# A change to a kernel

A Trainium2 kernel in raw Bass. Each change is traced through the code before it is run; then its result is given, and at the end why.

## The kernel

This version passes the check below. Parts that the changes do not touch are left out, as marked.

~~~python
import concourse.bass as bass
from concourse import mybir
from contextlib import ExitStack
B, D, HW = 16, 64, 256
HALF = B // 2
G = HALF
T = 2 * HW
HID, NODES, NE = 128, 64, 9
NODE = {"A": (0, 32), "B": (32, 48), "C": (48, 64)}
EDGES = [("A", "B"), ("B", "A"), ("A", "C"), ("C", "A"), ("B", "C"), ("C", "B"), ("A", "A"), ("B", "B"), ("C", "C")]
INNER, ST = 128, 16
BLK = INNER // ST
# ... lines 13 to 18 stand in the diff
EPS = 1e-5
R, _at = {}, 0
for _name, _n in (("b1", EXP * KC), ("bl", NE), ("b_in", 2), ("b_conv", 1), ("b_dt", 1),
                  ("b_out", 1), ("b2", EXP), ("cb2", 1), ("ln_g", EXP), ("ln_b", EXP)):
    R[_name] = _at
    _at += _n
# ... lines 25 to 38 stand in the diff
    return v.broadcast_to([*v.shape[:axis], n, *v.shape[axis + 1:]])
def build(nc, x, cW1, cb1, Wl, bl, Wr, Wf, bf, cW2, cb2, W_in, b_in, W_conv, b_conv, A_log, W_bc, b_bc,
# ... lines 41 to 44 left out
    AX = mybir.AxisListType.X
    dt_dram = nc.dram_tensor("dt_scratch", (2, BLK, NBLK, T), fp32, kind="Internal").ap()
    u_dram = nc.dram_tensor("u_scratch", (2, BLK, NBLK, T), fp32, kind="Internal").ap()
    ctx = ExitStack()
    with ctx:
        def sb(name, shape, dt=fp32):
            return ctx.enter_context(nc.sbuf_tensor(name, shape, dt))
        S = {n: ctx.enter_context(nc.semaphore(n)) for n in SEMS}
        def since(eng, name, count):
            if count <= 0:
                return
            eng.wait_ge(S[name], count)
        def so_far(g, ahead):
            return min(g + ahead, G)
# ... lines 59 to 69 left out
        ident = sb("ident", [128, 128])
# ... lines 71 to 73 left out
        gsel = sb("gsel", [128, NBLK])
        mask8 = sb("mask8", [128, BLK])
# ... lines 76 to 81 stand in the diff
        cols = sb("cols", [128, NROWS])
        bbc = sb("bbc", [2, ST])
        bbx = sb("bbx", [2, ST, BLK])
# ... lines 85 to 94 stand in the diff
        Aexp = sb("Aexp", [128, NBLK])
        Wbcs = sb("Wbcs", [128, 2 * ST])
        Wrep = sb("Wrep", [128, 2, ST, BLK])
        Wdts = sb("Wdts", [128, INNER])
        Wouts = sb("Wouts", [128, D])
        Wrt = sb("Wrt", [128, 2, EXP])
        brs = sb("brs", [128, EXP])
        W1H = sb("W1H", [128, EXP, FH], f32r)
        W1L = sb("W1L", [128, EXP, FH], f32r)
        W2s = sb("W2s", [128, EXP, KC, D])
# ... lines 105 to 112 stand in the diff
        rl = sb("rl", [128, T])
        u = rl
        dts = sb("dts", [128, 2, T])
# ... lines 116 to 122 stand in the diff
        sq2 = sb("sq2s", [128, HW])
        rs2 = sb("rs2s", [128, HW])
        rqs = sb("rqs", [128, HW])
        tns = sb("tns", [128, HW])
        xnt2 = sb("xnt2", [64, T])
# ... lines 128 to 133 stand in the diff
        hb = sb("hb", [128, 4, T])
        mes = sb("mes", [128, 4, HW])
# ... lines 136 to 150 left out
        Wrs_raw, at = within(buf0, 0, [NE, 2, HID])
        Wls, at = within(buf0, at, [NE, 2, HID])
        hT, at = within(buf0, at, [2, B, NODES])
        Wrsum, at = within(buf1, 0, [3, 2, HID])
        rT, at = within(buf1, at, [B, NODES])
        selWf, at = within(buf1[0:32], at, [EXP, 2, 64])
        Wfs, at = within(buf1, at, [HW])
        bfs, at = within(buf1, at, [HW])
        Wcv, at = within(buf1, at, [INNER])
        Asel, at = within(buf1, at, [ST, BLK])
        cb1s, at = within(buf1, at, [NODES])
        cW1bd, at = within(buf1, at, [2 * NODES])
        rows, at = within(buf1[0:NROWS], at, [128])
        assert at <= NBLK * T
        P = ctx.enter_context(nc.psum_tensor("P", [128, 8, 512], fp32))
        BB = 2
        XD, XA, XB, XC, YS = 3, 4, 5, 6, 7
        v = nc.vector
        a_ = nc.scalar
        pe = nc.tensor
        gp = nc.gpsimd
        def node_edges(t):
            return [i for i, (_, d) in enumerate(EDGES) if d == t]
        xv = x.rearrange("(h b) d l w -> h d b (l w)", h=2)
# ... lines 175 to 181 stand in the diff
            sp_.wait_ge(S["u"], g + 1)
            sp_.dma_start(u_dram[p].rearrange("e j t -> j e t"), u[:, :]).then_inc(S["u_out"], 16)
            if g == 0:
                sp_.wait_ge(S["res_ready"], 4)
            for c in range(CHUNKS):
# ... lines 187 to 193 stand in the diff
        def sp_out(sp_, g, p):
            sp_.wait_ge(S["acc"], EXP * (g + 1))
# ... lines 196 to 198 left out
        def _(sp_):
# ... lines 200 to 242 left out
            sp_out(sp_, G - 1, 1)
            sp_.wait_ge(S["out_sem"], 32 * G)
        def step_input(eng, by, g, p):
# ... lines 246 to 256 stand in the diff
            if n == 0:
                eng.wait_ge(S["cs"], g + 1)
            at = (SLOTS * g + n) % RING
            gp.tensor_tensor(hs[:, at, :, :], hs[:, at, :, :],
                             rep(Cs[:, p, :], 1, 2), ALU.mult).then_inc(S["cm"], 1)
        def pool_acc(eng, g, p, e):
# ... lines 263 to 265 left out
                prev = t1[:, p, :]
            else:
# ... lines 268 to 273 stand in the diff
            gp.memset(ident[:, :], 0.0).then_inc(S["k_zero"], 1)
            gp.memset(avg_m[:, :], 0.0).then_inc(S["k_zero"], 1)
            gp.memset(cW2bd[:, :], 0.0).then_inc(S["k_zero"], 1)
            gp.memset(Wrt[:, :, :], 0.0).then_inc(S["k_zero"], 1)
            gp.memset(pair_m[:, :], 0.5).then_inc(S["k_zero"], 1)
            gp.memset(gsel[:, :], 1.0).then_inc(S["k_zero"], 1)
            gp.memset(selWf[:, :, :, :], 0.0).then_inc(S["k_zero"], 1)
            gp.memset(selS[:, :, :], 0.0).then_inc(S["k_zero"], 1)
            eng.wait_ge(S["k_zero"], 8)
            for h in range(2):
                gp.memset(avg_m[64 * h:64 * h + 64, 64 * h:64 * h + 64], 1.0 / D).then_inc(S["k_misc"], 1)
            eng.wait_ge(S["k_misc"], 2)
            gp.affine_select(out=ident[:, :], in_=ident[:, :], compare_op=ALU.not_equal, fill=1.0, base=0,
                             pattern=[[-1, 128]], channel_multiplier=1).then_inc(S["k_ident"], 1)
# ... lines 288 to 297 left out
            gp.affine_select(out=gsel[:, :], in_=gsel[:, :], compare_op=ALU.is_ge, fill=0.0, base=BLK - 1,
                             pattern=[[BLK, NBLK]], channel_multiplier=-1).then_inc(S["k_sel"], 1)
            gp.affine_select(out=selWf[:, :, :, :], in_=selWf[:, :, :, :], compare_op=ALU.not_equal, fill=1.0, base=-EXP,
                             pattern=[[-1, EXP], [-2 * EXP, 2], [0, 64]], channel_multiplier=1).then_inc(S["k_sel"], 1)
# ... lines 302 to 311 stand in the diff
                gp.tensor_tensor(Wrsum[:, ti], Wrs_raw[:, e0], Wrs_raw[:, e1], ALU.add).then_inc(S["wrs_ready"], 1)
            eng.wait_ge(S["wrs_ready"], 3)
            for ti, t in enumerate("ABC"):
                gp.tensor_tensor(Wrsum[:, ti], Wrsum[:, ti], Wrs_raw[:, node_edges(t)[2]], ALU.add).then_inc(S["wrs_ready"], 1)
            eng.wait_ge(S["ld_ffn"], 32)
            eng.wait_ge(S["cols_ev"], 1)
            gp.tensor_tensor(W1g[:, :, :], W1r[:, :, :], rep(cols[:, R["ln_g"]:R["ln_g"] + EXP], 2, FH),
# ... lines 319 to 324 stand in the diff
                q = 1 - p
                def weighted(lo):
                    if prev is not None:
                        for e in range(lo, lo + 2):
                            pool_acc(eng, prev, q, e)
                pool_slot(eng, i, p, 0)
                if nxt is not None:
# ... lines 332 to 353 stand in the diff
            eng.wait_ge(S["cen1"], g + 1)
            since(eng, "var1", g)
# ... lines 356 to 362 stand in the diff
        def act_siluz(eng, g):
            eng.wait_ge(S["z_mm"], g + 1)
            since(eng, "c_rep_mm", g - 1)
# ... lines 366 to 376 left out
        def act_softplus(eng, g):
            eng.wait_ge(S["sp_abs"], g + 1)
            a_.activation(sp[:, :], sp[:, :], ACT.Exp, scale=-1.0).then_inc(S["sp_exp"], 1)
            eng.wait_ge(S["sp_exp"], g + 1)
            a_.activation(sp[:, :], sp[:, :], ACT.Ln, bias=onet[:, 0:1]).then_inc(S["sp_ln"], 1)
        def act_c(eng, g, p):
# ... lines 383 to 394 stand in the diff
            a_.activation(sq2[:, :], P[:, XB, 0:HW], ACT.Square).then_inc(S["sq2"], 1)
# ... lines 396 to 408 left out
        def act_wt(eng, g):
            eng.wait_ge(S["wtr"], 2 * (g + 1))
            since(eng, "wb_mm", EXP * g)
            a_.activation(wT[:, :], P[0:32, XD, 0:HW], ACT.Copy).then_inc(S["wtc"], 1)
        def act_wb(eng, g, r):
            eng.wait_ge(S["wb_mm"], EXP * g + 2 * r + 2)
            if r == 0:
                since(eng, "me", EXP * g)
            a_.activation(wbs[:, 2 * r:2 * r + 2, :].rearrange("p e f -> p (e f)"), P[:, YS, :], ACT.Copy).then_inc(S["wb"], 1)
# ... lines 418 to 423 left out
        def _(eng):
            for ap, src, sem in ((Wcv[:, :], W_conv, "ld_wssm"), (Als[:, :], A_log, "ld_wssm"), (Wins[0:64, :], W_in, "ld_wssm"),
                                 (Wins[64:128, :], W_in, "ld_wssm"), (Wbcs[:, :], W_bc, "ld_wssm"), (Wdts[:, :], W_dt, "ld_wssm"),
# ... lines 427 to 433 stand in the diff
            a_.activation(grs[:, :], gvar[:, :], ACT.Exp, scale=-0.5).then_inc(S["gn_rs"], 1)
            eng.wait_ge(S["prep1"], 4)
            eng.wait_ge(S["wmt_ev"], 2)
# ... lines 437 to 443 left out
            def body(i, p, nxt, nxt2, prev):
                q = 1 - p
                if nxt2 is not None:
                    act_lnA1(eng, nxt2)
# ... lines 448 to 485 stand in the diff
            act_siluz(eng, 0)
            act_silug(eng, 0)
            a_.preload_act_table_set("natural_log_exp_and_others")
# ... lines 489 to 493 left out
            a_.preload_act_table_set("silu_and_others")
            act_siluz(eng, 1)
            act_silug(eng, 1)
# ... lines 497 to 503 stand in the diff
            act_lnF2(eng, G - 1)
            act_router(eng, G - 1)
# ... lines 506 to 515 stand in the diff
            if n == 0:
                eng.wait_ge(S["b_mm"], g + 1)
            if n % 2 == 0:
                eng.wait_ge(S[f"u_in{c}"], 16 * (g + 1))
            since(eng, "scan", SLOTS * g + n)
# ... lines 521 to 544 stand in the diff
            since(eng, "u_out", 16 * g)
            v.tensor_scalar(rl[:, :], P[:, XA, :], bdt, 0.0, ALU.add, ALU.max).then_inc(S["sp_relu"], 1)
# ... lines 547 to 559 left out
        def dve_xn2(eng, g):
            eng.wait_ge(S["rq"], g + 1)
            since(eng, "xl2", g)
            for h in range(2):
                q = slice(64 * h, 64 * h + 64)
                v.tensor_tensor(xnt2[:, HW * h:HW * h + HW], P[q, XB, 0:HW], rqs[q, :], ALU.mult).then_inc(S["xn2"], 1)
# ... lines 566 to 586 stand in the diff
            eng.wait_ge(S["ms1"], g + 1)
            v.tensor_tensor(rt[:, 4], rt[:, 3], bc(1), ALU.is_equal).then_inc(S["o1"], 1)
            eng.wait_ge(S["o1"], g + 1)
            v.scalar_tensor_tensor(out=rt[:, 5], in0=rt[:, 4], scalar=-2.0, in1=rt[:, 2], op0=ALU.mult, op1=ALU.add).then_inc(S["e2"], 1)
            eng.wait_ge(S["e2"], g + 1)
            v.tensor_reduce(rv[:, 2], rt[:, 5], AX, ALU.max).then_inc(S["m2"], 1)
            eng.wait_ge(S["m2"], g + 1)
            v.tensor_tensor(rt[:, 6], rt[:, 5], bc(2), ALU.is_equal).then_inc(S["s2"], 1)
            v.tensor_scalar(rv[:, 4], rv[:, 2], 1.0, None, ALU.add).then_inc(S["den"], 1)
            eng.wait_ge(S["s2"], g + 1)
            v.tensor_tensor(rt[:, 7], rt[:, 6], rank[:, :, :], ALU.mult).then_inc(S["s2r"], 1)
            eng.wait_ge(S["den"], g + 1)
            v.reciprocal(rv[:, 5], rv[:, 4]).then_inc(S["rden"], 1)
            eng.wait_ge(S["s2r"], g + 1)
# ... lines 601 to 619 stand in the diff
                eng.wait_ge(S["wb"], EXP // 2 * g + e // 2 + 1)
            since(eng, "acc", EXP * g + max(e - 3, 0))
            v.scalar_tensor_tensor(out=mes[:, e % 4, :], in0=P[:, (XC, XD)[e // 2 % 2], HW * (e % 2):HW * (e % 2) + HW],
# ... lines 623 to 625 left out
        def _(eng):
# ... lines 627 to 647 left out
            v.tensor_reduce(mask8[:, :], ident[:, :].rearrange("p (j e) -> p e j", e=BLK), AX, ALU.add).then_inc(S["k_mask"], 1)
            eng.wait_ge(S["ld_wssm"], 160)
            eng.wait_ge(S["k_mask"], 1)
            v.tensor_tensor(Asel[:, :, :], rep(Als[:, :], 2, BLK), rep(mask8[:, :], 1, ST), ALU.mult).then_inc(S["a_selx"], 1)
# ... lines 652 to 661 left out
            v.tensor_copy(bbx[:, :, :], rep(bbc[:, :], 2, BLK)).then_inc(S["bbx"], 1)
# ... lines 663 to 668 left out
            for ti, t in enumerate("ABC"):
                lo, hi = NODE[t]
                v.tensor_scalar(mu[:, ti], mu[:, ti], 1.0 / (hi - lo), None, ALU.mult).then_inc(S["mu_ready"], 1)
            eng.wait_ge(S["prep1"], 4)
            v.tensor_copy(bbcol[:, :], P[:, 7, 208:210]).then_inc(S["bbcol"], 1)
            v.tensor_copy(cols[:, :], P[:, 7, 0:NROWS]).then_inc(S["cols_ev"], 1)
            for h in range(2):
                v.tensor_copy(WmT2[:, h, :], P[:, 7, 128:192]).then_inc(S["wmt_ev"], 1)
            eng.wait_ge(S["cols_ev"], 1)
            for ti, t in enumerate("ABC"):
                e0, e1, e2 = (R["bl"] + i for i in node_edges(t))
                v.tensor_tensor(blsum[:, ti:ti + 1], cols[:, e0:e0 + 1], cols[:, e1:e1 + 1], ALU.add).then_inc(S["bls_ready"], 1)
            eng.wait_ge(S["bls_ready"], 3)
            for ti, t in enumerate("ABC"):
                e2 = R["bl"] + node_edges(t)[2]
# ... lines 684 to 696 stand in the diff
            for i in range(2):
                v.tensor_copy(Wrep[:, i], rep(Wbcs[:, ST * i:ST * i + ST], 2, BLK)).then_inc(S["wbr"], 1)
# ... lines 699 to 703 left out
            for ti, t in enumerate("ABC"):
                lo, hi = NODE[t]
                n = hi - lo
                bank, at = ((4, 0), (5, 0), (5, B * n))[ti]
# ... lines 708 to 711 left out
                v.tensor_copy(selS[:, k, BLK * k:BLK * k + BLK], mask8[:, :]).then_inc(S["k_selu"], 1)
            eng.wait_ge(S["k_sel"], 6)
            v.tensor_copy(selW[:, :, :], selWf[:, :, :, :].rearrange("p e h d -> p e (h d)")).then_inc(S["k_selw"], 1)
# ... lines 715 to 732 left out
            def body(i, p, nxt, nxt2, prev):
# ... lines 734 to 748 left out
                if nxt2 is not None:
# ... lines 750 to 775 stand in the diff
                body(i, i % 2, i + 1 if i + 1 < G else None, i + 2 if i + 2 < G else None, i - 1 if i > 0 else None)
            dve_gate(eng, G - 1)
# ... lines 778 to 782 left out
            for e in range(EXP):
                dve_expert(eng, G - 1, e)
        def pe_sum(eng, g, k):
            eng.wait_ge(S["cm"], SLOTS * g + 2 * k + 2)
            if k == 0:
                since(eng, "yg", g)
                since(eng, "wb", EXP // 2 * min(g, G - 1))
            for q in range(4):
                n = 2 * k + q // 2
                last = pe.matmul(P[32 * q:32 * q + 32, YS, :], selS[:, k, :], hs[:, (SLOTS * g + n) % RING, q % 2, :],
                                 start=(k == 0), stop=(k == 3))
            last.then_inc(S["ysum"], 1)
        def pe_cenA(eng, g, bank=XD):
            since(eng, "me", EXP * (g - 3))
            pe.matmul(P[:, bank, 0:HW], cen_m[:, :], res[:, slice(g * HW, g * HW + HW)], start=True, stop=True).then_inc(S["cen1"], 1)
        def pe_varA(eng, g, bank=XD):
# ... lines 799 to 814 stand in the diff
        def pe_b(eng, g):
            eng.wait_ge(S["xc"], g + 1)
# ... lines 817 to 822 left out
        def pe_po(eng, g):
# ... lines 824 to 826 left out
            for h in range(2):
                last = pe.matmul(P[64 * h:64 * h + 64, XC, 0:HW], Wouts[:, :], ygs[:, HW * h:HW * h + HW], start=True, stop=True)
            last.then_inc(S["po"], 1)
        def pe_cenF(eng, g, p):
            eng.wait_ge(S["t1"], g + 1)
            since(eng, "gl", EXP * KC * g)
            pe.matmul(P[:, XB, 0:HW], cen_m[:, :], t1[:, p, :], start=True, stop=True).then_inc(S["cen2"], 1)
# ... lines 834 to 848 stand in the diff
        def pe_wb(eng, g, r):
            if r == 0:
                eng.wait_ge(S["wtc"], g + 1)
            else:
                eng.wait_ge(S["wb"], EXP // 2 * g + r)
            for e in (2 * r, 2 * r + 1):
                pe.matmul(P[:, YS, HW * (e % 2):HW * (e % 2) + HW], selW[:, e, :], wT[:, :],
                          start=True, stop=True).then_inc(S["wb_mm"], 1)
        def pe_f1(eng, g, r):
            e, k = r // KC, r % KC
# ... lines 859 to 866 stand in the diff
            pe.matmul(P[:, bank, :], W1H[:, e, 128 * k:128 * k + 128], X2[:, :], start=True, stop=False)
            pe.matmul(P[:, bank, :], W1L[:, e, 128 * k:128 * k + 128], X2[:, :], start=False, stop=True).then_inc(S["f1"], 1)
        def pe_f2(eng, g, r):
# ... lines 870 to 878 left out
            for h in range(2):
                last = pe.matmul(P[64 * h:64 * h + 64, (XC, XD)[pair % 2], HW * (e % 2):HW * (e % 2) + HW], W2s[:, e, k, :],
                                 hb[:, r % 4, HW * h:HW * h + HW], start=(k == 0), stop=(k == KC - 1))
            last.then_inc(S["f2"], 1)
        def pe_pair(eng, g, p):
            if p < EXP:
                pe_f1(eng, g, 2 * p)
                pe_f1(eng, g, 2 * p + 1)
            if p > 0:
                pe_f2(eng, g, 2 * p - 2)
# ... lines 889 to 895 stand in the diff
            eng.wait_ge(S["gn_agg"], HALF)
# ... lines 897 to 901 left out
            def features(fh):
                for b in range(HALF):
                    if fh == 0:
                        eng.wait_ge(S["gn_out"], b + 1)
                    last = pe.matmul(P[:, 2 * fh + b // 4, 128 * (b % 4):128 * (b % 4) + 128], gn[:, b, 128 * fh:128 * fh + 128],
# ... lines 907 to 935 left out
            for ti, t in enumerate("ABC"):
                todo = [(i, fh) for i in node_edges(t) for fh in range(2)]
                for n, (i, fh) in enumerate(todo):
                    last = pe.matmul(P[:, 6, B * ti:B * ti + B], Wls[:, i, fh, :], mu[:, "ABC".index(EDGES[i][0]), fh, :],
# ... lines 940 to 942 left out
            def outputs(c):
                eng.wait_ge(S["r_ready"], c // 2 + 1)
                for b in range(2 * c, 2 * c + 2):
                    for h in range(2):
                        last = pe.matmul(P[64 * h:64 * h + 64, c, HW * (b % 2):HW * (b % 2) + HW], rT[:, HALF * h + b, :], Wfs[:, :],
# ... lines 948 to 952 left out
            outputs(0)
# ... lines 954 to 966 stand in the diff
            mixed(3)
            pe_varA(eng, 0, XA)
# ... lines 969 to 978 left out
            for e in range(EXP):
                for k in range(KC):
                    last = pe.matmul(P[:, XB, KC * e + k:KC * e + k + 1], W1r[0:64, e, 128 * k:128 * k + 128],
# ... lines 982 to 984 left out
            pe_projg(eng, 1)
# ... lines 986 to 991 stand in the diff
                    pe_varA(eng, nxt2)
                if prev is not None:
                    pe_po(eng, prev)
                    pe_warm(eng, 2)
# ... lines 996 to 1035 stand in the diff
                    eng.wait_ge(S["k_selw"], 1)
                    eng.wait_ge(S["ld_dup"], 64)
# ... lines 1038 to 1042 left out
            pe_cenF(eng, G - 1, 1)
            pe_warm(eng, 4)
# ... lines 1045 to 1060 stand in the diff
        ('L1_attn_W_in', 'W_in'), ('L1_attn_b_in', 'b_in'), ('L1_attn_W_conv', 'W_conv'), ('L1_attn_b_conv', 'b_conv'),
        ('L1_attn_A_log', 'A_log'), ('L1_attn_W_bc', 'W_bc'), ('L1_attn_b_bc', 'b_bc'), ('L1_attn_W_dt', 'W_dt'),
# ... lines 1063 to 1080 left out
~~~

## The check

Each version is built for the chip and then run in the instruction-level simulator with its race detector on. The run must end, and the outputs must be finite and agree with the reference within bounds. A version can fail by a data race, a semaphore race, a deadlock, NaN or inf, wrong values, a read of memory that it has not written, or a refusal by the build. The simulator fills memory that was never written with NaN and refuses most reads of bytes that still belong to an earlier tile.

## Change 1, to the kernel above

~~~diff
--- before.py
+++ after.py
@@ -13,6 +13,8 @@
 NBLK = INNER // BLK
 SLOTS = NBLK // 2
 CHUNKS = 4
+BY_PE = (12, 13, 14, 15)
+EXP_ORDER = (0, 1, 2, 3, 4, 5, 6, 7, 8, 12, 9, 10, 13, 11, 14, 15)
 EXP, FH = 8, 256
 KC = FH // 128
 NROWS = EXP * KC + NE + 2 + 1 + 1 + 1 + EXP + 1 + EXP + EXP
@@ -25,14 +27,14 @@
 assert _at == NROWS
 SEMS = """ld_x0 ld_x1 ld_rows ld_wgn ld_wr ld_wl ld_wf ld_wssm ld_ffn ld_dup
 gn_stat gn_agg gn_avg gn_dev gn_dsq gn_var gn_ln gn_rs gn_out
-k_zero k_ident k_sel k_misc k_selu k_selw k_mask k_cw1 bbx bbcol
+k_zero k_ident k_sel k_misc k_selu k_seld k_selw k_mask k_cw1 bbx bbcol
 ht_mm ht_ev mu_ready wrs_ready o_mm c_mm bls_ready c_ev r_add r_ready out_mm out_ev y_mm res_ready
-prep1 cols_ev wmt_ev a_exp a_neg a_selx prep2 wz_hi wz_lo bz b1c wbr ffn_g ffn_h ffn_l
-cen1 sq1 var1 ln1 rs1 xn1 xh1 xl1 z_mm g_mm xc sg
-dtz_mm b_mm c_rep_mm sp_abs sp_exp sp_ln sp_relu cs dt u dt_out u_out dt_in0 dt_in1 dt_in2 dt_in3 u_in0 u_in1 u_in2 u_in3 col0 aexp
+prep1 cols_ev wmt_ev a_exp a_neg a_selx prep2 wz bz b1c wbr ffn_g ffn_h ffn_l
+cen1 sq1 var1 ln1 rs1 xn1 z_mm g_mm xc sg
+dtz_mm b_mm c_rep_mm sp_abs sp_exp sp_ln sp_relu cs dt u dt_out u_out dt_in0 dt_in1 dt_in2 dt_pe u_in0 u_in1 u_in2 u_in3 col0 aexp
 bm scan cm ysum
 yg po t1 cen2 sq2 var2 ln2 rs2 lnq rq tn xn2 xh2 xl2
-lg lgb m1 dd ex s1 ms1 o1 e2 m2 s2 s2r ms2 o2 den rden num wt vhi vlo wtr wtc wb_mm wb
+lg m1 dd ex s1 ms1 o1 e2 m2 s2 s2r ms2 o2 den rden num wt wn vhi vlo wtr wtc wb_mm wb
 f1 gl f2 me acc out_sem""".split()
 def rep(ap, axis, n):
     v = ap.unsqueeze(axis)
@@ -76,6 +78,7 @@
         selS = sb("selS", [128, 4, 32])
         selW = sb("selW", [32, EXP, 128], f32r)
         rank = sb("rank", [128, 4, EXP])
+        selD = sb("selD", [128, len(BY_PE), 128])
         epst = sb("epst", [128, 1])
         eps2t = sb("eps2t", [128, 1])
         onet = sb("onet", [128, 1])
@@ -85,10 +88,8 @@
         bbcol = sb("bbcol", [128, 2])
         Wins = sb("Wins", [128, 2 * INNER])
         WmT2 = sb("WmT2", [128, 2, 64])
-        WzH = sb("WzH", [128, 128], f32r)
-        WzL = sb("WzL", [128, 128], f32r)
-        WgH = sb("WgH", [128, 128], f32r)
-        WgL = sb("WgL", [128, 128], f32r)
+        Wzs = sb("Wzs", [128, 128])
+        Wgs = sb("Wgs", [128, 128])
         bz = sb("bz", [128, 1])
         Als = sb("Als", [128, ST])
         Aneg = sb("Aneg", [128, NBLK])
@@ -105,8 +106,7 @@
         b1c = sb("b1c", [128, EXP * KC])
         sq = sb("sq", [128, HW])
         rs = sb("rs", [128, HW])
-        xnt = sb("xnt", [64, T])
-        Xs = sb("Xs", [128, T], f32r)
+        xnt = sb("xnt", [128, HW])
         xc = sb("xc", [128, 2, T])
         sg = sb("sg", [128, 3, T])
         sp = sb("sp", [128, T])
@@ -116,7 +116,7 @@
         Cs = sb("Cs", [128, 2, T])
         av = sb("av", [128, NBLK, T])
         ub = sb("ub", [128, NBLK, T])
-        RING = 6
+        RING = 8
         hs = sb("hs", [128, RING, 2, T])
         ygs = sb("ygs", [128, T])
         t1 = sb("t1s", [128, 2, HW])
@@ -128,6 +128,7 @@
         X2 = sb("X2", [128, T], f32r)
         rt = sb("rt", [128, 12, 4, EXP])
         rv = sb("rv", [128, 8, 4])
+        ones_r = sb("ones_r", [1, 128])
         vv = sb("vv", [128, 2, 2, 2, EXP])
         wT = sb("wT", [32, HW], f32r)
         wbs = sb("wbs", [128, EXP, HW])
@@ -175,7 +176,7 @@
         ov = out.rearrange("(h b) d l w -> h d b (l w)", h=2)
         block = ctx.enter_context(nc.Block())
         def sp_spread(sp_, g, p):
-            since(sp_, "dt_in3", 16 * (g - 1))
+            since(sp_, "dt_in2", 16 * (g - 1))
             since(sp_, "u_in3", 16 * (g - 1))
             sp_.wait_ge(S["dt"], g + 1)
             sp_.dma_start(dt_dram[p].rearrange("e j t -> j e t"), dts[:, p, :]).then_inc(S["dt_out"], 16)
@@ -187,7 +188,8 @@
                 since(sp_, "scan", SLOTS * (g - 1) + 2 * c + 2)
                 if c == 0:
                     sp_.wait_ge(S["dt_out"], 16 * (g + 1))
-                sp_.dma_start(av[:, 4 * c:4 * c + 4, :], rep(dt_dram[p][:, 4 * c:4 * c + 4, :], 0, ST)).then_inc(S[f"dt_in{c}"], 16)
+                if 4 * c not in BY_PE:
+                    sp_.dma_start(av[:, 4 * c:4 * c + 4, :], rep(dt_dram[p][:, 4 * c:4 * c + 4, :], 0, ST)).then_inc(S[f"dt_in{c}"], 16)
                 if c == 0:
                     sp_.wait_ge(S["u_out"], 16 * (g + 1))
                 sp_.dma_start(ub[:, 4 * c:4 * c + 4, :], rep(u_dram[p][:, 4 * c:4 * c + 4, :], 0, ST)).then_inc(S[f"u_in{c}"], 16)
@@ -246,11 +248,13 @@
             eng.wait_ge(S["sp_ln"], g + 1)
             eng.wait_ge(S["sp_relu"], g + 1)
             since(eng, "dt_out", 16 * (g - 1))
+            since(eng, "dt_pe", len(BY_PE) * (g - 1))
             by.tensor_tensor(dts[:, p, :], rl[:, :], sp[:, :], ALU.add).then_inc(S["dt"], 1)
             eng.wait_ge(S["dt"], g + 1)
             by.tensor_tensor(u[:, :], dts[:, p, :], xc[:, p, :], ALU.mult).then_inc(S["u"], 1)
         def pool_restart(eng, g, c):
-            eng.wait_ge(S[f"dt_in{c}"], 16 * (g + 1))
+            if 4 * c not in BY_PE:
+                eng.wait_ge(S[f"dt_in{c}"], 16 * (g + 1))
             gp.memset(av[:, 4 * c:4 * c + 4, :].rearrange("p m (h f) -> p m h f", h=2)[:, :, :, 0:1], 0.0).then_inc(S["col0"], 1)
         def pool_slot(eng, g, p, n):
             eng.wait_ge(S["scan"], SLOTS * g + n + 1)
@@ -268,6 +272,23 @@
                 eng.wait_ge(S["acc"], EXP * g + e)
                 prev = acc[:, p, :]
             gp.tensor_tensor(acc[:, p, :], prev, mes[:, e % 4, :], ALU.add).then_inc(S["acc"], 1)
+        def pool_xlow(eng, g):
+            eng.wait_ge(S["xh2"], g + 1)
+            gp.tensor_tensor(X2[64:128, :], xnt2[:, :], X2[0:64, :], ALU.subtract).then_inc(S["xl2"], 1)
+        def pool_router(eng, g):
+            eng.wait_ge(S["o2"], g + 1)
+            gp.tensor_tensor(rt[:, 9], rt[:, 8], rep(rv[:, 2], 2, EXP), ALU.mult).then_inc(S["num"], 1)
+            eng.wait_ge(S["num"], g + 1)
+            gp.tensor_tensor(rt[:, 10], rt[:, 9], rt[:, 4], ALU.add).then_inc(S["wt"], 1)
+            eng.wait_ge(S["wt"], g + 1)
+            eng.wait_ge(S["rden"], g + 1)
+            gp.tensor_tensor(rt[:, 11], rt[:, 10], rep(rv[:, 5], 2, EXP), ALU.mult).then_inc(S["wn"], 1)
+            eng.wait_ge(S["wn"], g + 1)
+            w4 = rt[:, 11].rearrange("p (q h) e -> p q h e", h=2)
+            since(eng, "wtr", 2 * g)
+            gp.tensor_copy(vv[:, :, :, 0, :].bitcast(f32r), w4).then_inc(S["vhi"], 1)
+            eng.wait_ge(S["vhi"], g + 1)
+            gp.tensor_tensor(vv[:, :, :, 1, :], w4, vv[:, :, :, 0, :], ALU.subtract).then_inc(S["vlo"], 1)
         @block.gpsimd
         def _(eng):
             gp.memset(cW1bd[:, :], 0.0).then_inc(S["k_cw1"], 1)
@@ -302,10 +323,14 @@
             gp.memset(epst[:, :], EPS).then_inc(S["k_misc"], 1)
             gp.memset(eps2t[:, :], EPS * EPS).then_inc(S["k_misc"], 1)
             gp.memset(onet[:, :], 1.0).then_inc(S["k_misc"], 1)
+            gp.memset(ones_r[:, :], 1.0).then_inc(S["k_misc"], 1)
             for e in range(EXP):
                 gp.memset(rank[:, :, e:e + 1], float(EXP - e)).then_inc(S["k_misc"], 1)
             eng.wait_ge(S["k_ident"], 1)
             gp.tensor_tensor(cen_m[:, :], ident[:, :], avg_m[:, :], ALU.subtract).then_inc(S["k_misc"], 1)
+            for k, m in enumerate(BY_PE):
+                gp.tensor_copy(selD[:, k, :].rearrange("p (s e) -> p s e", e=BLK),
+                               rep(ident[:, BLK * m:BLK * m + BLK], 1, ST)).then_inc(S["k_seld"], 1)
             eng.wait_ge(S["ld_wr"], 32)
             for ti, t in enumerate("ABC"):
                 e0, e1, e2 = node_edges(t)
@@ -319,6 +344,8 @@
                              ALU.mult).then_inc(S["ffn_g"], 1)
             eng.wait_ge(S["ffn_h"], 1)
             gp.tensor_tensor(W1L[:, :, :], W1g[:, :, :], W1H[:, :, :], ALU.subtract).then_inc(S["ffn_l"], 1)
+            eng.wait_ge(S["res_ready"], 4)
+            pool_restart(eng, 0, 3)
             for c in range(2):
                 pool_restart(eng, 0, c)
             def body(i, p, nxt, nxt2, prev):
@@ -332,22 +359,29 @@
                     step_input(eng, gp, nxt, q)
                 pool_restart(eng, i, 2)
                 pool_slot(eng, i, p, 1)
+                if prev is not None:
+                    pool_xlow(eng, prev)
+                    pool_router(eng, prev)
                 pool_slot(eng, i, p, 2)
-                pool_restart(eng, i, 3)
                 pool_slot(eng, i, p, 3)
+                pool_slot(eng, i, p, 4)
                 weighted(0)
-                pool_slot(eng, i, p, 4)
+                pool_slot(eng, i, p, 5)
                 weighted(2)
-                pool_slot(eng, i, p, 5)
+                pool_slot(eng, i, p, 6)
+                if nxt is not None and i > 0:
+                    pool_restart(eng, nxt, 0)
+                    pool_restart(eng, nxt, 1)
                 weighted(4)
-                pool_slot(eng, i, p, 6)
                 pool_slot(eng, i, p, 7)
-                if nxt is not None:
+                if nxt is not None and i == 0:
                     pool_restart(eng, nxt, 0)
                     pool_restart(eng, nxt, 1)
                 weighted(6)
             for i in range(G):
                 body(i, i % 2, i + 1 if i + 1 < G else None, i + 2 if i + 2 < G else None, i - 1 if i > 0 else None)
+            pool_xlow(eng, G - 1)
+            pool_router(eng, G - 1)
             for e in range(EXP):
                 pool_acc(eng, G - 1, 1, e)
         def act_lnA1(eng, g, bank=XD):
@@ -356,7 +390,7 @@
             a_.activation(sq[:, :], P[:, bank, 0:HW], ACT.Square).then_inc(S["sq1"], 1)
         def act_lnA2(eng, g, bank=XD):
             eng.wait_ge(S["var1"], g + 1)
-            since(eng, "xn1", 2 * g)
+            since(eng, "xn1", g)
             a_.activation(rs[:, :], P[:, bank, HW:T], ACT.Ln, bias=epst[:, 0:1]).then_inc(S["ln1"], 1)
             eng.wait_ge(S["ln1"], g + 1)
             a_.activation(rs[:, :], rs[:, :], ACT.Exp, scale=-0.5).then_inc(S["rs1"], 1)
@@ -383,12 +417,18 @@
             eng.wait_ge(S["c_rep_mm"], g + 1)
             since(eng, "cm", SLOTS * (g - 1))
             a_.activation(Cs[:, p, :], P[:, XC, :], ACT.Identity, bias=bbcol[:, 1:2]).then_inc(S["cs"], 1)
-        def act_decay(eng, g, lo, hi):
-            for m in range(lo, hi):
-                if m % 4 == 0:
-                    eng.wait_ge(S[f"dt_in{m // 4}"], 16 * (g + 1))
+        def act_decay(eng, g, *blocks):
+            for m in blocks:
                 steps = av[:, m, :].rearrange("p (h f) -> p h f", h=2)[:, :, 1:HW]
-                a_.activation(steps, steps, ACT.Exp, scale=Aneg[:, m:m + 1]).then_inc(S["aexp"], 1)
+                if m in BY_PE:
+                    eng.wait_ge(S["dt_pe"], len(BY_PE) * g + BY_PE.index(m) + 1)
+                    since(eng, "scan", SLOTS * (g - 1) + m // 2 + 1)
+                    dt_of = P[:, YS if m == 14 else XA, :].rearrange("p (h f) -> p h f", h=2)[:, :, 1:HW]
+                else:
+                    if m % 4 == 0:
+                        eng.wait_ge(S[f"dt_in{m // 4}"], 16 * (g + 1))
+                    dt_of = steps
+                a_.activation(steps, dt_of, ACT.Exp, scale=Aneg[:, m:m + 1]).then_inc(S["aexp"], 1)
         def act_lnF1(eng, g):
             eng.wait_ge(S["cen2"], g + 1)
             since(eng, "var2", g)
@@ -427,7 +467,7 @@
                                  *((Wouts[32 * q:32 * q + 32, :], W_out.rearrange("(c q e) n -> q c e n", c=4, q=4)[q], "ld_wssm") for q in range(4))):
                 eng.dma_start(ap, src).then_inc(S[sem], 16)
             a_.preload_act_table_set("natural_log_exp_and_others")
-            eng.wait_ge(S["k_misc"], 4)
+            eng.wait_ge(S["k_misc"], 5)
             eng.wait_ge(S["gn_var"], 1)
             a_.activation(gvar[:, :], P[:, 0, 2 * HALF:3 * HALF], ACT.Ln, bias=epst[:, 0:1]).then_inc(S["gn_ln"], 1)
             eng.wait_ge(S["gn_ln"], 1)
@@ -448,38 +488,38 @@
                 act_decay(eng, i, 4, 5)
                 if nxt2 is not None:
                     act_lnA2(eng, nxt2)
-                act_decay(eng, i, 5, 6)
+                act_decay(eng, i, 6, 7)
                 if prev is not None:
                     act_lnF1(eng, prev)
-                act_decay(eng, i, 6, 7)
+                act_decay(eng, i, 8, 12)
                 if prev is not None:
                     act_lnF2(eng, prev)
                 if nxt is not None:
                     act_c(eng, nxt, q)
+                act_decay(eng, i, 9, 10, 13)
                 if prev is not None:
                     act_router(eng, prev)
-                act_decay(eng, i, 7, 11)
-                if prev is not None:
-                    act_wt(eng, prev)
-                act_decay(eng, i, 11, NBLK)
+                act_decay(eng, i, 11, 14, 15)
                 if prev is not None:
                     a_.preload_act_table_set("gelu_and_others")
                     for n in range(EXP):
                         act_gelu(eng, prev, n)
-                        if n < EXP // 2:
-                            act_wb(eng, prev, n)
+                        if n == 1:
+                            act_wt(eng, prev)
+                        if n in range(2, 6):
+                            act_wb(eng, prev, n - 2)
                 if nxt2 is not None:
                     a_.preload_act_table_set("silu_and_others")
                     act_siluz(eng, nxt2)
                     act_silug(eng, nxt2)
                 a_.preload_act_table_set("natural_log_exp_and_others")
                 if nxt is not None:
-                    act_decay(eng, nxt, 0, 2)
+                    act_decay(eng, nxt, 0, 1)
                 if nxt2 is not None:
                     act_abs(eng, nxt2)
                     act_softplus(eng, nxt2)
                 if nxt is not None:
-                    act_decay(eng, nxt, 2, 4)
+                    act_decay(eng, nxt, 2, 3)
             act_lnA1(eng, 0, XA)
             act_lnA2(eng, 0, XA)
             a_.preload_act_table_set("silu_and_others")
@@ -497,7 +537,7 @@
             a_.preload_act_table_set("natural_log_exp_and_others")
             act_abs(eng, 1)
             act_softplus(eng, 1)
-            act_decay(eng, 0, 0, 4)
+            act_decay(eng, 0, 0, 1, 2, 3)
             for i in range(G):
                 body(i, i % 2, i + 1 if i + 1 < G else None, i + 2 if i + 2 < G else None, i - 1 if i > 0 else None)
             act_lnF1(eng, G - 1)
@@ -506,10 +546,10 @@
             a_.preload_act_table_set("gelu_and_others")
             for n in range(EXP):
                 act_gelu(eng, G - 1, n)
-                if n == 0:
+                if n == 1:
                     act_wt(eng, G - 1)
-                if n < EXP // 2:
-                    act_wb(eng, G - 1, n)
+                if n in range(2, 6):
+                    act_wb(eng, G - 1, n - 2)
         ring = P[:, 0:2, :]
         def dve_slot(eng, g, n):
             c = n // 2
@@ -521,24 +561,16 @@
             v.scalar_tensor_tensor(out=ring, in0=rep(P[:, BB, :], 1, 2), scalar=bbcol[:, 0:1], in1=ub[:, 2 * n:2 * n + 2, :],
                                    op0=ALU.add, op1=ALU.mult).then_inc(S["bm"], 1)
             eng.wait_ge(S["bm"], SLOTS * g + n + 1)
-            eng.wait_ge(S["aexp"], NBLK * g + 2 * n + 2)
+            eng.wait_ge(S["aexp"], NBLK * g + max(EXP_ORDER.index(2 * n), EXP_ORDER.index(2 * n + 1)) + 1)
             if n % 2 == 0:
-                eng.wait_ge(S["col0"], CHUNKS * g + c + 1)
+                eng.wait_ge(S["col0"], 1 if 2 * n in BY_PE else (CHUNKS - 1) * g + c + 2)
             since(eng, "ysum", 4 * g + n // 2 + 1 - RING // 2)
             v.tensor_tensor_scan(hs[:, (SLOTS * g + n) % RING].rearrange("p a t -> p (a t)"), av[:, 2 * n:2 * n + 2, :].rearrange("p a t -> p (a t)"),
                                  ring.rearrange("p a t -> p (a t)"), 0.0, ALU.mult, ALU.add).then_inc(S["scan"], 1)
         def dve_xn(eng, g, bank=XD):
             eng.wait_ge(S["rs1"], g + 1)
-            since(eng, "xl1", g)
-            for h in range(2):
-                q = slice(64 * h, 64 * h + 64)
-                v.tensor_tensor(xnt[:, HW * h:HW * h + HW], P[q, bank, 0:HW], rs[q, :], ALU.mult).then_inc(S["xn1"], 1)
-        def dve_xsplit(eng, g):
-            eng.wait_ge(S["xn1"], 2 * (g + 1))
             since(eng, "g_mm", g)
-            v.tensor_copy(Xs[0:64, :], xnt[:, :]).then_inc(S["xh1"], 1)
-            eng.wait_ge(S["xh1"], g + 1)
-            v.tensor_tensor(Xs[64:128, :], xnt[:, :], Xs[0:64, :], ALU.subtract).then_inc(S["xl1"], 1)
+            v.tensor_tensor(xnt[:, :], P[:, bank, 0:HW], rs[:, :], ALU.mult).then_inc(S["xn1"], 1)
         def dve_relu(eng, g):
             bdt = cols[:, R["b_dt"]:R["b_dt"] + 1]
             eng.wait_ge(S["sp_abs"], g + 1)
@@ -566,21 +598,17 @@
             eng.wait_ge(S["xn2"], 2 * (g + 1))
             since(eng, "f1", EXP * KC * g)
             v.tensor_copy(X2[0:64, :], xnt2[:, :]).then_inc(S["xh2"], 1)
-            eng.wait_ge(S["xh2"], g + 1)
-            v.tensor_tensor(X2[64:128, :], xnt2[:, :], X2[0:64, :], ALU.subtract).then_inc(S["xl2"], 1)
         def dve_router1(eng, g):
+            logits = P[:, YS, 0:4 * EXP].rearrange("p (c e) -> p c e", e=EXP)
             eng.wait_ge(S["lg"], 2 * (g + 1))
-            since(eng, "dd", g)
-            v.tensor_tensor(rt[:, 0], P[:, XB, HW:HW + 4 * EXP].rearrange("p (c e) -> p c e", e=EXP),
-                            rep(brs[:, :], 1, 4), ALU.add).then_inc(S["lgb"], 1)
-            eng.wait_ge(S["lgb"], g + 1)
-            v.tensor_reduce(rv[:, 0], rt[:, 0], AX, ALU.max).then_inc(S["m1"], 1)
+            v.tensor_reduce(rv[:, 0], logits, AX, ALU.max).then_inc(S["m1"], 1)
             eng.wait_ge(S["m1"], g + 1)
             since(eng, "ex", g)
-            v.tensor_tensor(rt[:, 1], rt[:, 0], rep(rv[:, 0], 2, EXP), ALU.subtract).then_inc(S["dd"], 1)
+            v.tensor_tensor(rt[:, 1], logits, rep(rv[:, 0], 2, EXP), ALU.subtract).then_inc(S["dd"], 1)
         def dve_router2(eng, g):
             bc = lambda k: rep(rv[:, k], 2, EXP)
             eng.wait_ge(S["ex"], g + 1)
+            since(eng, "wn", g)
             v.scalar_tensor_tensor(out=rt[:, 3], in0=rt[:, 2], scalar=1.0, in1=rank[:, :, :], op0=ALU.is_ge, op1=ALU.mult).then_inc(S["s1"], 1)
             eng.wait_ge(S["s1"], g + 1)
             v.tensor_reduce(rv[:, 1], rt[:, 3], AX, ALU.max).then_inc(S["ms1"], 1)
@@ -601,19 +629,6 @@
             v.tensor_reduce(rv[:, 3], rt[:, 7], AX, ALU.max).then_inc(S["ms2"], 1)
             eng.wait_ge(S["ms2"], g + 1)
             v.tensor_tensor(rt[:, 8], rt[:, 7], bc(3), ALU.is_equal).then_inc(S["o2"], 1)
-            eng.wait_ge(S["o2"], g + 1)
-            v.tensor_tensor(rt[:, 9], rt[:, 8], bc(2), ALU.mult).then_inc(S["num"], 1)
-            eng.wait_ge(S["num"], g + 1)
-            v.tensor_tensor(rt[:, 10], rt[:, 9], rt[:, 4], ALU.add).then_inc(S["wt"], 1)
-            eng.wait_ge(S["wt"], g + 1)
-            eng.wait_ge(S["rden"], g + 1)
-            v.tensor_tensor(rt[:, 11], rt[:, 10], bc(5), ALU.mult).then_inc(S["vhi"], 1)
-            eng.wait_ge(S["vhi"], 2 * g + 1)
-            w4 = rt[:, 11].rearrange("p (q h) e -> p q h e", h=2)
-            since(eng, "wtr", 2 * g)
-            v.tensor_copy(vv[:, :, :, 0, :].bitcast(f32r), w4).then_inc(S["vhi"], 1)
-            eng.wait_ge(S["vhi"], 2 * g + 2)
-            v.tensor_tensor(vv[:, :, :, 1, :], w4, vv[:, :, :, 0, :], ALU.subtract).then_inc(S["vlo"], 1)
         def dve_expert(eng, g, e):
             if e % 2 == 0:
                 eng.wait_ge(S["f2"], EXP * KC * g + 2 * KC * (e // 2 + 1))
@@ -684,13 +699,9 @@
                 v.tensor_tensor(blsum[:, ti:ti + 1], blsum[:, ti:ti + 1], cols[:, e2:e2 + 1], ALU.add).then_inc(S["bls_ready"], 1)
             eng.wait_ge(S["bls_ready"], 6)
             eng.wait_ge(S["prep2"], 2)
-            v.tensor_copy(WzH[:, :], P[:, 7, 0:128]).then_inc(S["wz_hi"], 1)
-            by_sum = lambda w: w.rearrange("p (q c e) -> p q c e", q=4, c=4)
-            by_block = lambda w: w.rearrange("p (c q e) -> p q c e", c=4, q=4)
-            v.tensor_copy(by_sum(WgH[:, :]), by_block(Wins[:, INNER:2 * INNER])).then_inc(S["wz_hi"], 1)
-            eng.wait_ge(S["wz_hi"], 2)
-            v.tensor_tensor(WzL[:, :], P[:, 7, 0:128], WzH[:, :], ALU.subtract).then_inc(S["wz_lo"], 1)
-            v.tensor_tensor(by_sum(WgL[:, :]), by_block(Wins[:, INNER:2 * INNER]), by_sum(WgH[:, :]), ALU.subtract).then_inc(S["wz_lo"], 1)
+            v.tensor_copy(Wzs[:, :], P[:, 7, 0:128]).then_inc(S["wz"], 1)
+            v.tensor_copy(Wgs[:, :].rearrange("p (q c e) -> p q c e", q=4, c=4),
+                          Wins[:, INNER:2 * INNER].rearrange("p (c q e) -> p q c e", c=4, q=4)).then_inc(S["wz"], 1)
             v.tensor_tensor(bz[:, :], P[:, 7, 128:129], cols[:, R["b_conv"]:R["b_conv"] + 1], ALU.add).then_inc(S["bz"], 1)
             eng.wait_ge(S["a_exp"], 1)
             v.tensor_scalar(Aneg[:, :], Aexp[:, :], -1.0, None, ALU.mult).then_inc(S["a_neg"], 1)
@@ -750,26 +761,23 @@
                     dve_xn(eng, nxt2)
                 if prev is not None:
                     dve_router1(eng, prev)
+                    dve_xn2(eng, prev)
+                if prev is not None:
                     dve_router2(eng, prev)
-                    dve_xn2(eng, prev)
-                if nxt2 is not None:
-                    dve_xsplit(eng, nxt2)
                 dve_slot(eng, i, 2)
                 dve_slot(eng, i, 3)
+                dve_slot(eng, i, 4)
                 experts(0)
-                dve_slot(eng, i, 4)
+                dve_slot(eng, i, 5)
                 experts(2)
-                dve_slot(eng, i, 5)
+                dve_slot(eng, i, 6)
                 experts(4)
-                dve_slot(eng, i, 6)
                 dve_slot(eng, i, 7)
                 experts(6)
             dve_xn(eng, 0, XA)
-            dve_xsplit(eng, 0)
             dve_relu(eng, 0)
             step_input(eng, v, 0, 0)
             dve_xn(eng, 1)
-            dve_xsplit(eng, 1)
             eng.wait_ge(S["prep2"], 3)
             v.tensor_tensor(b1c[:, :], P[:, XB, 0:EXP * KC], cols[:, R["b1"]:R["b1"] + EXP * KC], ALU.add).then_inc(S["b1c"], 1)
             for i in range(G):
@@ -799,16 +807,18 @@
             eng.wait_ge(S["sq1"], g + 1)
             pe.matmul(P[:, bank, HW:T], avg_m[:, :], sq[:, :], start=True, stop=True).then_inc(S["var1"], 1)
         def pe_projz(eng, g):
-            eng.wait_ge(S["xl1"], g + 1)
+            eng.wait_ge(S["xn1"], g + 1)
             since(eng, "sp_relu", g)
             since(eng, "gl", EXP * KC * (g - 2) - 1)
-            pe.matmul(P[:, XA, :], WzH[:, :], Xs[:, :], start=True, stop=False)
-            pe.matmul(P[:, XA, :], WzL[:, :], Xs[:, :], start=False, stop=True).then_inc(S["z_mm"], 1)
+            for h in range(2):
+                last = pe.matmul(P[:, XA, HW * h:HW * h + HW], Wzs[64 * h:64 * h + 64, :], xnt[64 * h:64 * h + 64, :], start=True, stop=True)
+            last.then_inc(S["z_mm"], 1)
         def pe_projg(eng, g):
             since(eng, "cs", g)
             since(eng, "me", EXP * (g - 2) - 2)
-            pe.matmul(P[:, XC, :], WgH[:, :], Xs[:, :], start=True, stop=False)
-            pe.matmul(P[:, XC, :], WgL[:, :], Xs[:, :], start=False, stop=True).then_inc(S["g_mm"], 1)
+            for h in range(2):
+                last = pe.matmul(P[:, XC, HW * h:HW * h + HW], Wgs[64 * h:64 * h + 64, :], xnt[64 * h:64 * h + 64, :], start=True, stop=True)
+            last.then_inc(S["g_mm"], 1)
         def pe_dtz(eng, g):
             eng.wait_ge(S["xc"], g + 1)
             pe.matmul(P[:, XA, :], Wdts[:, :], xc[:, g % 2, :], start=True, stop=True).then_inc(S["dtz_mm"], 1)
@@ -834,15 +844,25 @@
         def pe_varF(eng, g):
             eng.wait_ge(S["sq2"], g + 1)
             pe.matmul(P[:, XB, HW:T], avg_m[:, :], sq2[:, :], start=True, stop=True).then_inc(S["var2"], 1)
+        def pe_spread(eng, g, m):
+            eng.wait_ge(S["dt"], g + 1)
+            if m == BY_PE[0]:
+                eng.wait_ge(S["sp_relu"], so_far(g, 2))
+            elif m == 14:
+                since(eng, "dd", g)
+            else:
+                eng.wait_ge(S["aexp"], NBLK * g + EXP_ORDER.index(m - 1 if m == 13 else m - 2) + 1)
+            pe.matmul(P[:, YS if m == 14 else XA, :], selD[:, m - BY_PE[0], :], dts[:, g % 2, :],
+                      start=True, stop=True).then_inc(S["dt_pe"], 1)
         def pe_router(eng, g):
             eng.wait_ge(S["tn"], g + 1)
-            eng.wait_ge(S["lnq"], g + 1)
             for q in range(2):
-                pe.matmul(P[:, XB, HW + 2 * EXP * q:HW + 2 * EXP * q + 2 * EXP], tns[:, 128 * q:128 * q + 128],
-                          Wrt[:, :, :].rearrange("p h e -> p (h e)"), start=True, stop=True).then_inc(S["lg"], 1)
+                at = P[:, YS, 2 * EXP * q:2 * EXP * q + 2 * EXP]
+                pe.matmul(at, tns[:, 128 * q:128 * q + 128], Wrt[:, :, :].rearrange("p h e -> p (h e)"), start=True, stop=False)
+                pe.matmul(at, ones_r[:, :], rep(brs[0:1, :], 1, 2), start=False, stop=True).then_inc(S["lg"], 1)
         def pe_wt(eng, g):
             eng.wait_ge(S["vlo"], g + 1)
-            eng.wait_ge(S["xn1"], 2 * so_far(g, 4))
+            eng.wait_ge(S["xn1"], so_far(g, 4))
             since(eng, "me", EXP * g)
             for q in range(2):
                 pe.transpose(P[0:32, XD, 128 * q:128 * q + 128], vv[:, q].rearrange("p h r e -> p (h r e)"), ident[:, :]).then_inc(S["wtr"], 1)
@@ -859,8 +879,7 @@
             if r == 0:
                 eng.wait_ge(S["xl2"], g + 1)
                 eng.wait_ge(S["sp_relu"], so_far(g, 2))
-            if r == 1:
-                eng.wait_ge(S["lgb"], g + 1)
+                eng.wait_ge(S["aexp"], NBLK * so_far(g, 2))
             if r >= 2:
                 eng.wait_ge(S["gl"], EXP * KC * g + r - 1)
             bank = (XA, XB)[r % 2]
@@ -889,7 +908,7 @@
                 pe_f2(eng, g, 2 * p - 1)
         def pe_warm(eng, n, bank=YS):
             for _ in range(n):
-                pe.matmul(P[:, bank, :], WzH[:, :], W1H[:, 0:2, :].rearrange("p e f -> p (e f)"), start=True, stop=True)
+                pe.matmul(P[:, bank, :], W1H[:, 0, 0:128], W1H[:, 0:2, :].rearrange("p e f -> p (e f)"), start=True, stop=True)
         @block.tensor
         def _(eng):
             eng.wait_ge(S["k_sel"], 6)
@@ -954,13 +973,13 @@
             outputs(1)
             eng.wait_ge(S["c_ev"], 3)
             eng.wait_ge(S["r_add"], 3)
-            eng.wait_ge(S["wz_lo"], 2)
+            eng.wait_ge(S["wz"], 2)
             eng.wait_ge(S["bz"], 1)
             mixed(0)
             outputs(2)
             mixed(1)
             outputs(3)
-            eng.wait_ge(S["k_misc"], 14)
+            eng.wait_ge(S["k_misc"], 15)
             eng.wait_ge(S["res_ready"], 1)
             pe_cenA(eng, 0, XA)
             mixed(2)
@@ -986,6 +1005,7 @@
             pe_dtz(eng, 1)
             pe_cenA(eng, 2)
             eng.wait_ge(S["k_selu"], 4)
+            eng.wait_ge(S["k_seld"], len(BY_PE))
             def body(i, p, nxt, nxt2, prev):
                 q = 1 - p
                 if nxt2 is not None:
@@ -996,40 +1016,43 @@
                     pe_cenF(eng, prev, q)
                 if nxt is not None:
                     pe_c(eng, nxt)
-                if prev is not None:
-                    pe_warm(eng, 2)
+                pe_spread(eng, i, 12)
+                if prev is not None:
                     pe_varF(eng, prev)
+                    pe_warm(eng, 4)
+                    pe_router(eng, prev)
+                pe_spread(eng, i, 13)
+                if prev is not None:
+                    eng.wait_ge(S["dd"], prev + 1)
+                    pe_warm(eng, 4)
+                pe_spread(eng, i, 14)
+                pe_spread(eng, i, 15)
+                if prev is not None:
+                    pe_pair(eng, prev, 0)
                     pe_warm(eng, 6)
-                    pe_router(eng, prev)
-                    pe_warm(eng, 12)
+                    pe_pair(eng, prev, 1)
                     pe_wt(eng, prev)
-                    pe_warm(eng, 6)
-                    pe_pair(eng, prev, 0)
-                    pe_warm(eng, 8)
-                    pe_wb(eng, prev, 0)
-                    for n in range(1, 4):
+                    for n in range(2, 6):
                         pe_pair(eng, prev, n)
-                        pe_wb(eng, prev, n)
-                    pe_pair(eng, prev, 4)
-                pe_sum(eng, i, 0)
-                pe_sum(eng, i, 1)
-                if prev is not None:
-                    for n in range(5, 8):
+                        pe_wb(eng, prev, n - 2)
+                    for n in range(6, 8):
                         pe_pair(eng, prev, n)
-                pe_sum(eng, i, 2)
                 if nxt2 is not None:
                     pe_projz(eng, nxt2)
                     pe_projg(eng, nxt2)
                 if prev is not None:
                     pe_pair(eng, prev, 8)
+                pe_sum(eng, i, 0)
+                pe_sum(eng, i, 1)
                 if nxt2 is not None:
                     pe_dtz(eng, nxt2)
                 if nxt is not None:
                     pe_b(eng, nxt)
+                pe_sum(eng, i, 2)
                 if i + 3 < G:
                     pe_cenA(eng, i + 3)
                 if prev is not None:
-                    pe_warm(eng, 8, XB)
+                    pe_warm(eng, 4, XB)
                 pe_sum(eng, i, 3)
             for i in range(G):
                 if i == 1:
@@ -1045,16 +1068,16 @@
             pe_varF(eng, G - 1)
             pe_warm(eng, 6)
             pe_router(eng, G - 1)
+            eng.wait_ge(S["dd"], G)
             pe_warm(eng, 8)
             pe_pair(eng, G - 1, 0)
-            pe_warm(eng, 8)
+            pe_warm(eng, 4)
+            pe_pair(eng, G - 1, 1)
             pe_wt(eng, G - 1)
-            pe_warm(eng, 2)
-            pe_wb(eng, G - 1, 0)
-            for n in range(1, 4):
+            for n in range(2, 6):
                 pe_pair(eng, G - 1, n)
-                pe_wb(eng, G - 1, n)
-            for n in range(4, 9):
+                pe_wb(eng, G - 1, n - 2)
+            for n in range(6, 9):
                 pe_pair(eng, G - 1, n)
 _INS = [('x', 'x'), ('L0_conv_W1', 'cW1'), ('L0_conv_b1', 'cb1'), ('L0_conv_Wl', 'Wl'), ('L0_conv_bl', 'bl'),
         ('L0_conv_Wr', 'Wr'), ('L0_conv_Wf', 'Wf'), ('L0_conv_bf', 'bf'), ('L0_conv_W2', 'cW2'), ('L0_conv_b2', 'cb2'),
~~~

### Trace

1. The hunks, in the diff's order.
- Constants: `BY_PE` and `EXP_ORDER` are new.
- SEMS: `k_seld`, `dt_pe`, `wz`, `wn` are added; `dt_in3`, `xh1`, `xl1`, `lgb`, `wz_hi`, `wz_lo` go.
- Buffers: `selD`, `Wzs`, `Wgs`, `ones_r` are new, `xnt` is reshaped, `Xs` goes, and RING goes 6 to 8.
- sp_spread: no dt DMA for chunk 3.
- step_input: waits `dt_pe`. pool_restart: no DMA wait for chunk 3.
- Pool: new `pool_xlow` and `pool_router`, selD copies, one restart of chunk 3, reordered slots.
- ACT: act_decay takes a block list and reads PSUM XA or YS for blocks 12 to 15; wt and wb move.
- DVE: new aexp and col0 counts, xn in one operation, logits read from YS, router tail moved to Pool.
- PE: projz and projg in plain fp32, new `pe_spread`, router bias by matmul, a new aexp wait in f1, body order changed.

2. Do the ACT blocks follow EXP_ORDER? The prologue gives 0,1,2,3. The body gives (4,5), (6,7), (8,12), (9,10,13), (11,14,15), and then the next step's (0,1), (2,3). The sequence is 0..8,12,9,10,13,11,14,15, equal to the tuple. DVE slot 4 waits for max(8,10)+1 = 11, slot 5 for 14, slot 6 for 13, slot 7 for 16. All are right.

3. Does col0 count right? Pool issues chunk 3 once (1), then step 0 chunks 0, 1, 2 (2, 3, 4), then step 1 chunks (5, 6, 7). DVE waits `(CHUNKS - 1) * g + c + 2`: 2, 3, 4 for g=0 and 5, 6, 7 for g=1. For slot 6 it waits for 1. The exps write only columns `1:HW`, and no DMA now writes chunk 3, so its zeros last.

4. Is chunk 3 of `av` free when Pool clears it? hT spans words 4608 to 6656 of buf0 and chunk 3 starts at 6144, so an overlap is possible if av is buf0. Pool waits `res_ready` 4, the same point after which SP was allowed to overwrite these buffers. This closes.

5. Ring of 8. Scan waits `ysum` 4g + n//2 + 1 - 4, which is the previous step's sum over the same pair. The slot (8g+n)%8 was last read by exactly that sum. PE can therefore sum late without starving DVE in the same step.

6. k_misc counts: avg 2, epst 3, eps2t 4, onet 5, ones_r 6, rank 14, cen_m 15. ACT waits 5 and PE waits 15, both consistent. selD is waited for through `k_seld` 4. For `brs`, PE now reads row 0; its load is in left-out lines, and PE waits `ld_dup` 64 at i==1, so nothing printed shows a fault.

7. Router on Pool: the operands rt, rv and vv are all SBUF, which GpSimd may touch. Each dependent pair has a wait (`num`, `wt`, `wn`, `vhi`). DVE's next rewrite of rt[:,3..] and rv[:,2] waits `wn` g. This closes.

8. PSUM bank XA in a middle trip, i=3, prev=2. `pe_spread` 12 waits `sp_relu` 5, that is relu(4), so XA is free. Spread 13 waits aexp 48+9+1 = 58, so block 12 has been read. Spread 15 waits aexp index(13)+1 = 13 past 48, so block 13 has been read. The next writer of XA is pe_f1 with r=0, which waits `NBLK * so_far(g, 2)` = 16*4 = 64, so every exp of step 3 is done. That same wait protects YS, holding spread 14, from the `pe_warm(eng, 6)` that follows. In a middle trip both banks are protected, and the guard sits inside pe_f1.

9. Is the guard present in the first trip? With i=0, prev is None, so no pe_pair is issued and no PE instruction waits aexp 16. PE's printed sequence for i=0 after pe_c(1) is: spread 12, spread 13 (aexp 10), spread 14 into YS (`since(eng, "dd", 0)` returns at once), spread 15 into XA (aexp 13), then `pe_projz(eng, 2)`.

10. What does pe_projz(2) wait for? `eng.wait_ge(S["xn1"], 3)`, `since(eng, "sp_relu", 2)`, and `since(eng, "gl", EXP * KC * (g - 2) - 1)`, whose count is -1, so nothing. Its matmuls write `P[:, XA, ...]` over both halves. The reader still due is ACT's block 15 of step 0, `a_.activation(steps, dt_of, ACT.Exp, ...)` with dt_of = P[:, XA].

11. Could xn1 = 3 or sp_relu = 2 imply that exp 15 is complete? dve_xn(2) waits `rs1` 3, which act_lnA2(2) produces after `act_decay(eng, i, 4, 5)` and before blocks 6 and on; exp 15 is ACT's last decay of step 0. sp_relu 2 was already required by spread 12, before spread 15 was even issued. Neither orders anything behind exp 15. PE's own last knowledge of ACT is aexp 13, with blocks 11, 14 and 15 still ahead. So projz(2) can follow spread 15 immediately while ACT is still on block 11 or 14. Finding: write after read on XA is unordered between PE and ACT, and PE would also clobber the data.

12. YS in the same trip: spread 14 is read by ACT. PE then does projz(2), projg(2) and `pe_sum(eng, 0, 0)`, which waits `cm` 2; `yg` and `wb` have count 0. cm 2 follows scans 1 and 2, which need aexp 4 only. So the YS write is also unordered against exp 14. The skill's PSUM page says two engines on one bank and quadrant at once raise a collision, with colliding reads wrong.

13. Remaining places. wT: gelu 0 and 1 need pairs 0 and 1, which PE issues before pe_wt. ACT's wb(n-2) follows gelu n, while PE's pe_wb(n-2) follows pair n, so no cycle shows. The final trip has so_far = G and aexp 128, which is met. `dd` is waited for before warm overwrites the logits in YS, so that closes.

14. Weighing: no hang appears in the printed order, and the first-trip body of PE is fully printed. The XA overwrite in step 0 is unguarded on every schedule, and YS likewise. Later steps are guarded through pe_f1. The forecast is a data race reported in step 0, on XA between pe_projz(2) and the exp of block 15. The numbers would be wrong too, but the detector should meet the race first.

Verdict before the run: it fails with a data race (chance of passing: 5 in 100).

### Result

The version failed with a data race.

~~~text
PsumBankConflict: PSUM bank conflict (core 0): PE WRITE(P) and the earlier PE WRITE(P) both use PSUM bank 4, partitions 0-31, and nothing orders them: the earlier instruction is PE instruction #71 and engine PE is only synchronized with PE instructions through #70. PSUM collision: two Tensor Engine matmuls from different row tiles (stationary operands at SBUF partitions 0 and 64, tiling mode 64x128) write the same PSUM bank quadrant (partitions 0-127 and 0-127) without ordering. The PE array runs different row tiles of one tiling mode concurrently; on trn2 this is NRT error 1004 (PSUM_COLLISION) at 4 or more fp32 columns per matmul and silently wrong sums at 1-2 columns.
Prior Instruction I-3161 :  PE Matmult wait:S[xn1]>=1 out=[dt.float32@P_set+2048:[[4096, 128], [1, 256]]] in=[dt.float32@xnt_set:[[256, 64], [1, 256]], dt.float32@Wzs_set:[[128, 64], [1, 128]]] start_tensor_calc=True stop_tensor_calc=True tile_size=(64, 128) tile_position=(0, 0) 
Current Instruction I-3162 :  PE Matmult out=[dt.float32@P_set+2304:[[4096, 128], [1, 256]]] in=[dt.float32@xnt_set+16384:[[256, 64], [1, 256]], dt.float32@Wzs_set+8192:[[128, 64], [1, 128]]] start_tensor_calc=True stop_tensor_calc=True tile_size=(64, 128) tile_position=(64, 0)  update:S[z_mm]++1
~~~

## Why change 1 failed

Another version passed the same check. Against the failing version (the hunks that bear on the fault; 4 others are left out):

~~~diff
--- before.py
+++ after.py
@@ -88,8 +88,8 @@
         bbcol = sb("bbcol", [128, 2])
         Wins = sb("Wins", [128, 2 * INNER])
         WmT2 = sb("WmT2", [128, 2, 64])
-        Wzs = sb("Wzs", [128, 128])
-        Wgs = sb("Wgs", [128, 128])
+        Wzs = sb("Wzs", [128, 2, 128])
+        Wgs = sb("Wgs", [128, 2, 128])
         bz = sb("bz", [128, 1])
         Als = sb("Als", [128, ST])
         Aneg = sb("Aneg", [128, NBLK])
@@ -300,7 +297,9 @@
             gp.memset(gsel[:, :], 1.0).then_inc(S["k_zero"], 1)
             gp.memset(selWf[:, :, :, :], 0.0).then_inc(S["k_zero"], 1)
             gp.memset(selS[:, :, :], 0.0).then_inc(S["k_zero"], 1)
-            eng.wait_ge(S["k_zero"], 8)
+            gp.memset(Wzs[:, :, :], 0.0).then_inc(S["k_zero"], 1)
+            gp.memset(Wgs[:, :, :], 0.0).then_inc(S["k_zero"], 1)
+            eng.wait_ge(S["k_zero"], 10)
             for h in range(2):
                 gp.memset(avg_m[64 * h:64 * h + 64, 64 * h:64 * h + 64], 1.0 / D).then_inc(S["k_misc"], 1)
             eng.wait_ge(S["k_misc"], 2)
@@ -699,9 +698,12 @@
                 v.tensor_tensor(blsum[:, ti:ti + 1], blsum[:, ti:ti + 1], cols[:, e2:e2 + 1], ALU.add).then_inc(S["bls_ready"], 1)
             eng.wait_ge(S["bls_ready"], 6)
             eng.wait_ge(S["prep2"], 2)
-            v.tensor_copy(Wzs[:, :], P[:, 7, 0:128]).then_inc(S["wz"], 1)
-            v.tensor_copy(Wgs[:, :].rearrange("p (q c e) -> p q c e", q=4, c=4),
-                          Wins[:, INNER:2 * INNER].rearrange("p (c q e) -> p q c e", c=4, q=4)).then_inc(S["wz"], 1)
+            eng.wait_ge(S["k_zero"], 10)
+            for h in range(2):
+                q = slice(64 * h, 64 * h + 64)
+                v.tensor_copy(Wzs[q, h, :], P[q, 7, 0:128]).then_inc(S["wz"], 1)
+                v.tensor_copy(Wgs[q, h, :].rearrange("p (q c e) -> p q c e", q=4, c=4),
+                              Wins[q, INNER:2 * INNER].rearrange("p (c q e) -> p q c e", c=4, q=4)).then_inc(S["wz"], 1)
             v.tensor_tensor(bz[:, :], P[:, 7, 128:129], cols[:, R["b_conv"]:R["b_conv"] + 1], ALU.add).then_inc(S["bz"], 1)
             eng.wait_ge(S["a_exp"], 1)
             v.tensor_scalar(Aneg[:, :], Aexp[:, :], -1.0, None, ALU.mult).then_inc(S["a_neg"], 1)
@@ -794,6 +796,7 @@
             eng.wait_ge(S["cm"], SLOTS * g + 2 * k + 2)
             if k == 0:
                 since(eng, "yg", g)
+                eng.wait_ge(S["aexp"], NBLK * g + EXP_ORDER.index(14) + 1)
                 since(eng, "wb", EXP // 2 * min(g, G - 1))
             for q in range(4):
                 n = 2 * k + q // 2
@@ -809,15 +812,16 @@
         def pe_projz(eng, g):
             eng.wait_ge(S["xn1"], g + 1)
             since(eng, "sp_relu", g)
+            since(eng, "aexp", NBLK * (g - 1))
             since(eng, "gl", EXP * KC * (g - 2) - 1)
             for h in range(2):
-                last = pe.matmul(P[:, XA, HW * h:HW * h + HW], Wzs[64 * h:64 * h + 64, :], xnt[64 * h:64 * h + 64, :], start=True, stop=True)
+                last = pe.matmul(P[:, XA, HW * h:HW * h + HW], Wzs[:, h, :], xnt[:, :], start=True, stop=True)
             last.then_inc(S["z_mm"], 1)
         def pe_projg(eng, g):
             since(eng, "cs", g)
             since(eng, "me", EXP * (g - 2) - 2)
             for h in range(2):
-                last = pe.matmul(P[:, XC, HW * h:HW * h + HW], Wgs[64 * h:64 * h + 64, :], xnt[64 * h:64 * h + 64, :], start=True, stop=True)
+                last = pe.matmul(P[:, XC, HW * h:HW * h + HW], Wgs[:, h, :], xnt[:, :], start=True, stop=True)
             last.then_inc(S["g_mm"], 1)
         def pe_dtz(eng, g):
             eng.wait_ge(S["xc"], g + 1)
@@ -973,7 +977,7 @@
             outputs(1)
             eng.wait_ge(S["c_ev"], 3)
             eng.wait_ge(S["r_add"], 3)
-            eng.wait_ge(S["wz"], 2)
+            eng.wait_ge(S["wz"], 4)
             eng.wait_ge(S["bz"], 1)
             mixed(0)
             outputs(2)
~~~

The reported pair is the first `pe_projz`: I-3161 waits `xn1>=1`, and I-3162 increments `z_mm`. The loop issues `Wzs[64 * h:64 * h + 64, :]` against `xnt[64 * h:64 * h + 64, :]`, so h=0 uses stationary partitions 0 to 63 and h=1 uses 64 to 127. These are tile positions (0, 0) and (64, 0) in tiling mode 64x128. Both write all 128 output partitions of `P[:, XA, ...]`, bank 4, columns 0 to 255 and 256 to 511. Disjoint columns do not help, because the unit is bank × quadrant. No wait stands between the two matmuls.

The deciding rule is in the message and in the Trainium skill's PSUM page: different row tiles may not write one bank × quadrant at the same time. `pe_projg` has the same form on XC (not run).

The repair gives `Wzs` and `Wgs` a half index, zeroes them, fills only rows `q` of half h, and contracts all of `xnt[:, :]`. Both matmuls then use the full array, and the zero rows remove the other half's input. The waits on `k_zero` 10 and `wz` 4 order the new fills. This cures the fault.

A chip would be harmed: the page measured error 1004 at 4 or more fp32 columns, and each matmul here has 256. The kernel before the change was protected by full-height operands, `WzH[:, :]` with `Xs[:, :]`.

The trace in hindsight. The outcome was reached by a wrong cause. Step 1 noted "projz and projg in plain fp32", but no step examined their two 64-row stationary slices. Step 10 came closest, saying "matmuls write `P[:, XA, ...]` over both halves", and looked only at ACT.

Step 14 is false: "a data race reported in step 0, on XA between pe_projz(2) and the exp of block 15". The report names the two halves of `pe_projz(0)`, in the prologue.

The XA and YS hazards of steps 9 to 12 recount correctly but were not run. The passing version has neither: `pe_projz` gains aexp `NBLK * (g - 1)`, 16 for g=2, and `pe_sum` gains aexp 15 for step 0. Step 6 left the `brs` load open on left-out lines.

To carry over. When a full-height matmul is split into matmuls over different partition slices of the stationary operand, check that no two unordered ones write the same PSUM bank and quadrant, even at disjoint columns.
